# A change to a kernel

A Trainium2 kernel in raw Bass. Each change is traced through the code before it is run; then its result is given, and at the end why.

## The inputs

The reference program's inputs, by name, type and shape:

~~~text
x: float32 [4096, 256]
adj: float32 [4096, 4096]
L0_gnn_W: float32 [256, 256]
L0_gnn_b: float32 [256]
L1_gnn_W: float32 [256, 256]
~~~

## The kernel

This version passes the check below. Parts that the changes do not touch are left out, as marked.

~~~python
from contextlib import ExitStack
import concourse.bass as bass
from concourse import mybir
P = 128
N = 4096
F = 256
T = N // P
C = 4
Q = T // C
W = C * P
CHUNKS = Q * Q
RAW = 3
BYTES = 9
RING = 3
HIDS = 8
BANKS = 8
KT = F // P
G = F + 4
FW = 2 * F + 4
F32 = mybir.dt.float32
F32R = mybir.dt.float32r
U8 = mybir.dt.uint8
U32 = mybir.dt.uint32
ALU = mybir.AluOpType
ACT = mybir.ActivationFunctionType
AXIS = mybir.AxisListType
LN_EPS = 1e-5
EPS = 1e-10
ATANH_MAX = 0.99999988079071044921875
ATANH_TOP = 8.317766166719343
SERIES_BELOW = 0.25
SERIES = [2.0 / (2 * n + 1) for n in range(6)]
FIRST = [(0, 8), (8, 16), (16, 24), (24, 28), (28, 32)]
SECOND = [(0, 8), (8, 16), (16, 24), (24, 28), (28, 32)]
def adj_resnorm(nc, x, x_cols, adj_cols, w0, bias, w1, out):
    x_rows = x.rearrange("(q p c) f -> p q (c f)", p=P, c=C)
    out_rows = out.rearrange("(q p c) f -> q p (c f)", p=P, c=C)
    with ExitStack() as ctx:
        def sb(name, shape, dt=F32):
            return ctx.enter_context(nc.sbuf_tensor(name, shape, dt))
        def sem(name):
            return ctx.enter_context(nc.semaphore(name))
        feats = sb("feats", [P, T, FW], F32R)
        nodes = sb("nodes", [P, T, F])
        wide = sb("wide", [P, T * G])
        ring = sb("ring", [P, RING, C, W], F32R)
        raw = sb("raw", [P, RAW, C, W])
        marks = sb("marks", [P, BYTES, C, W], U8)
        w0_sb = sb("w0_sb", [P, KT, F])
        w1_sb = sb("w1_sb", [P, KT, F])
        bias_sb = sb("bias_sb", [P, F])
        ident = sb("ident", [P, P])
        x1T = sb("x1T", [P, 2, F])
        junk = sb("junk", [P, F])
        deg_parts = sb("deg_parts", [P, T, Q])
        stats = sb("stats", [P, T, 6])
        moments = sb("moments", [P, T, 2])
        spread = sb("spread", [P, 2, T])
        roots = sb("roots", [P, 2, T])
        exponents = sb("exponents", [P, 2, T])
        halves = sb("halves", [P, 2, T])
        pair = sb("pair", [P, 2, T])
        pair_roots = sb("pair_roots", [P, 2, T])
        below = sb("below", [P, T], U32)
        one = {n: sb(n, [P, T]) for n in (
            "deg", "inv_deg", "ratio", "mx_ss", "nom_ss", "u_ss", "x_norm", "v1", "v2", "v3", "arg", "fun",
            "mx_square", "mx_norm", "scale", "gamma1", "coef", "inv_den", "alpha", "den", "u_square", "u_norm",
            "variance", "rstd", "warm")}
        xT = wide[:, 0:T * F].rearrange("p (q k i) -> p q k i", q=Q, k=KT)
        x_again = wide[:, 0:T * F].rearrange("p (t f) -> p t f", t=T)
        mx = x_again
        sums = wide[:, :].rearrange("p (t g) -> p t g", t=T)
        hid = nodes[:, T - HIDS:T, :]
        banks = ctx.enter_context(nc.psum_tensor("banks", [P, BANKS, 512], F32))
        acc = banks[:, 0:C, :]
        p_rows = banks[:, C:C + 2, :]
        p_dense = banks[:, C + 2:C + 4, :]
        w0_landed = sem("w0_landed")
        bias_landed = sem("bias_landed")
        w1_landed = sem("w1_landed")
        xT_landed = [sem(f"xT_landed{q}") for q in range(Q)]
        x_landed = [sem(f"x_landed{g}") for g in range(4)]
        raw_landed = [sem(f"raw_landed{i}") for i in range(RAW)]
        const_ready = sem("const_ready")
        dense_done = sem("dense_done")
        hid_ready = sem("hid_ready")
        hi_done = sem("hi_done")
# ... lines 88 to 90 left out
        chunk_done = sem("chunk_done")
        tile_done = sem("tile_done")
        hi_stored = sem("hi_stored")
        sum_ready = sem("sum_ready")
        x1_ready = sem("x1_ready")
        x1_transposed = sem("x1_transposed")
        x1T_stored = sem("x1T_stored")
        mx_done = sem("mx_done")
        mx_stored = sem("mx_stored")
        scale_ready = sem("scale_ready")
# ... lines 101 to 116 left out
        def _(sp):
            def load_xT(q):
                sp.dma_start(xT[:, q, :, :], x_cols[q]).then_inc(xT_landed[q], 16)
            def load_chunk(n):
                if RAW <= n < CHUNKS + RAW:
                    sp.wait_ge(marked, n - RAW + 1)
                if n >= CHUNKS + RAW:
                    sp.wait_ge(ring_ready, n - RAW + 1)
                sp.dma_start(raw[:, n % RAW, :, :], adj_cols[(n % CHUNKS) // Q, n % Q])\
                    .then_inc(raw_landed[n % RAW], 16)
            sp.dma_start(w0_sb[:, :, :], w0.rearrange("(k p) n -> p k n", p=P)).then_inc(w0_landed, 16)
            load_xT(0)
            sp.dma_start(bias_sb[:, :], bias.rearrange("(a n) -> a n", a=1).broadcast_to((P, F)))\
                .then_inc(bias_landed, 16)
            load_xT(1)
            load_chunk(0)
            load_xT(2)
            load_chunk(1)
            load_xT(3)
            load_chunk(2)
            for q in range(4, Q):
                load_xT(q)
            for n in range(RAW, CHUNKS):
                load_chunk(n)
                if n == 12:
                    sp.wait_ge(dense_done, T)
                    for g in range(4):
                        sp.dma_start(x_again[:, 8 * g:8 * (g + 1), :].rearrange("p (q c) f -> p q (c f)", c=C),
                                     x_rows[:, 2 * g:2 * (g + 1), :]).then_inc(x_landed[g], 16)
                if n == 20:
                    sp.dma_start(w1_sb[:, :, :], w1.rearrange("(k p) n -> p k n", p=P)).then_inc(w1_landed, 16)
            for n in range(CHUNKS, 2 * CHUNKS):
                load_chunk(n)
            for q in range(Q):
                sp.wait_ge(rows_out, C * (q + 1))
                sp.dma_start(out_rows[q], nodes[:, C * q:C * (q + 1), :].rearrange("p c f -> p (c f)"))\
                    .then_inc(out_stored, 16)
            sp.wait_ge(out_stored, 16 * Q)
        @block.gpsimd
        def _(pool):
            pool.memset(ident[:, :], 0.0).then_inc(const_ready, 1)
            pool.wait_ge(const_ready, 1)
            pool.affine_select(out=ident[:, :], in_=ident[:, :], compare_op=ALU.not_equal, fill=1.0, base=0,
                               pattern=[[-1, P]], channel_multiplier=1).then_inc(const_ready, 1)
            pool.memset(exponents[:, 0, :], -0.5)
            pool.memset(exponents[:, 1, :], 0.5)
            pool.memset(halves[:, :, :], 0.5)
            pool.memset(one["warm"][:, :], 0.5)
            pool.memset(feats[:, :, 2 * F + 1:2 * F + 2].bitcast(F32), 1.0)
            pool.memset(feats[:, :, 2 * F + 3:FW].bitcast(F32), 0.0).then_inc(const_ready, 1)
            for t in range(T):
                pool.wait_ge(hi_done, t + 1)
                pool.tensor_tensor(feats[:, t, F:2 * F], hid[:, t % HIDS, :], feats[:, t, 0:F].bitcast(F32),
                                   ALU.subtract).then_inc(split_done, 1)
            class Asked:
                made = 0
            def power(dst, src, exponent):
                Asked.made += 1
                pool.wait_ge(pow_arg, Asked.made)
                pool.tensor_tensor(dst, src, exponent, ALU.pow).then_inc(pow_done, 1)
            def spread_roots(g):
                at = slice(*FIRST[g])
                power(roots[:, :, at], spread[:, :, at], exponents[:, :, at])
            def length(g):
                at = slice(*FIRST[g])
                power(one["mx_norm"][:, at], one["mx_square"][:, at], halves[:, 0, at])
            pool.wait_ge(const_ready, 3)
            spread_roots(0)
            spread_roots(1)
            length(0)
            spread_roots(2)
            length(1)
            spread_roots(3)
            length(2)
            spread_roots(4)
            length(3)
            length(4)
            for g in range(len(SECOND)):
                at = slice(*SECOND[g])
                power(pair_roots[:, :, at], pair[:, :, at], halves[:, :, at])
                power(one["u_norm"][:, at], one["u_square"][:, at], halves[:, 0, at])
                power(one["rstd"][:, at], one["variance"][:, at], exponents[:, 0, at])
        @block.scalar
        def _(act):
            class Asked:
                made, warmed = 0, 0
            def warm(which):
                act.wait_ge(warmed, Asked.warmed) if Asked.warmed else None
                Asked.warmed += 1
                act.activation(one["warm"][:, 1:2], one["warm"][:, 0:1], which).then_inc(warmed, 1)
            def function(at, which, following):
                Asked.made += 1
                act.wait_ge(act_arg, Asked.made)
                act.activation(one["fun"][:, at], one["arg"][:, at], which).then_inc(act_done, 1)
                if following is not None:
                    warm(following)
            def high_part(t):
                act.wait_ge(hid_ready, t + 1)
                act.activation(feats[:, t, 0:F], hid[:, t % HIDS, :], ACT.Copy).then_inc(hi_done, 1)
            def convert(n):
                if n < CHUNKS:
                    act.wait_ge(marked, n + 1)
                    src = marks[:, n % BYTES, :, :]
                else:
                    act.wait_ge(raw_landed[n % RAW], 16 * (n // RAW + 1))
                    src = raw[:, n % RAW, :, :]
                if n >= RING:
                    act.wait_ge(chunk_done, n - RING + 1)
                act.activation(ring[:, n % RING, :, :], src, ACT.Copy).then_inc(ring_ready, 1)
            def wait_tile(b, c):
                if c < C - 1:
                    act.wait_ge(tile_done, (C - 1) * b + c + 1)
                else:
                    act.wait_ge(chunk_done, Q * (b + 1))
            def store_high(b):
                for c in range(C):
                    t = C * b + c
                    wait_tile(b, c)
                    act.activation(nodes[:, t, :], acc[:, c, 0:F], ACT.Copy).then_inc(hi_stored, 1)
            def store_x1T(t):
                act.wait_ge(x1_transposed, t + 1)
                act.wait_ge(mx_done, t - 1) if t > 1 else None
                act.activation(x1T[:, t % 2, :], p_rows[:, t % 2, 0:F], ACT.Copy).then_inc(x1T_stored, 1)
            def store_mx(t):
                act.wait_ge(mx_done, t + 1)
                act.activation(mx[:, t, :], p_dense[:, t % 2, 0:F], ACT.Copy).then_inc(mx_stored, 1)
                act.wait_ge(mx_stored, 2 * t + 1)
                act.activation(junk[:, :], p_dense[:, t % 2, 0:F], ACT.Square,
                               accum_out=one["mx_ss"][:, t:t + 1]).then_inc(mx_stored, 1)
            def middle(first, end):
                for t in range(first, end):
                    store_x1T(t)
                    if t > 0:
                        store_mx(t - 1)
            def high_features(q):
                act.wait_ge(chunk_done, CHUNKS - Q + q + 1)
                for t in range(C * q, C * (q + 1)):
                    act.activation(feats[:, t, 0:F], mx[:, t, :], ACT.Identity, scale=one["scale"][:, t:t + 1])\
                        .then_inc(hi1_done, 1)
            def store_sums(b):
                for c in range(C):
                    t = C * b + c
                    wait_tile(Q + b, c)
                    act.activation(sums[:, t, :], acc[:, c, 0:G], ACT.Copy).then_inc(sums_stored, 1)
                    act.wait_ge(squares_stored, t)
                    act.activation(junk[:, :], acc[:, c, 0:F], ACT.Square,
                                   accum_out=one["nom_ss"][:, t:t + 1]).then_inc(squares_stored, 1)
            def squares(first, end):
                for t in range(first, end):
                    act.wait_ge(square_arg, t + 1)
                    act.wait_ge(u_ss_done, t)
                    act.activation(junk[:, :], sums[:, t, 0:F], ACT.Square,
                                   accum_out=one["u_ss"][:, t:t + 1]).then_inc(u_ss_done, 1)
            act.wait_ge(const_ready, 3)
            for q in range(Q):
                for t in range(C * q, C * (q + 1)):
                    high_part(t)
                if q < RING:
                    convert(q)
            for n in range(RING, CHUNKS - 6):
                convert(n)
                if n % Q == 1 and n > Q:
                    store_high(n // Q - 1)
            convert(CHUNKS - 6)
            warm(ACT.Ln)
            middle(0, 4)
            convert(CHUNKS - 5)
            middle(4, 8)
            store_mx(7)
            convert(CHUNKS - 4)
            function(slice(0, 8), ACT.Ln, ACT.Tanh)
            store_x1T(8)
            middle(9, 12)
            convert(CHUNKS - 3)
            function(slice(0, 8), ACT.Tanh, ACT.Ln)
            middle(12, 16)
            store_mx(15)
            convert(CHUNKS - 2)
            for q in range(2):
                act.wait_ge(scale_ready, 1)
                high_features(q)
            function(slice(8, 16), ACT.Ln, ACT.Tanh)
            store_x1T(16)
            middle(17, 20)
            convert(CHUNKS - 1)
            function(slice(8, 16), ACT.Tanh, ACT.Ln)
            middle(20, 24)
            store_mx(23)
            convert(CHUNKS)
            act.wait_ge(scale_ready, 2)
            high_features(2)
            high_features(3)
            convert(CHUNKS + 1)
            store_high(Q - 1)
            function(slice(16, 24), ACT.Ln, ACT.Tanh)
            store_x1T(24)
            middle(25, 28)
            store_mx(27)
            function(slice(16, 24), ACT.Tanh, ACT.Ln)
            convert(CHUNKS + 2)
            act.wait_ge(scale_ready, 3)
            high_features(4)
            high_features(5)
            convert(CHUNKS + 3)
            function(slice(24, 28), ACT.Ln, ACT.Tanh)
            function(slice(24, 28), ACT.Tanh, ACT.Ln)
            act.wait_ge(scale_ready, 4)
            high_features(6)
            convert(CHUNKS + 4)
            store_x1T(28)
            middle(29, 32)
            store_mx(31)
            convert(CHUNKS + 5)
            function(slice(28, 32), ACT.Ln, ACT.Tanh)
            function(slice(28, 32), ACT.Tanh, ACT.Ln)
            act.wait_ge(scale_ready, 5)
            high_features(7)
            convert(CHUNKS + 6)
            convert(CHUNKS + 7)
            ends = {end // C - 1: g for g, (_, end) in enumerate(SECOND)}
            for b in range(Q):
# ... lines 338 to 357 left out
        def _(pe):
            def hidden(t):
                q, c = divmod(t, C)
                if c == 0:
                    pe.wait_ge(xT_landed[q], 16)
                if t >= BANKS:
                    pe.wait_ge(hid_ready, t - BANKS + 1)
                for k in range(KT):
                    last = pe.matmul(banks[:, t % BANKS, 0:F], xT[:, q, k, c * P:(c + 1) * P], w0_sb[:, k, :],
                                     start=(k == 0), stop=(k == KT - 1))
                last.then_inc(dense_done, 1)
            def chunk0(n):
                b, q = divmod(n, Q)
                pe.wait_ge(ring_ready, n + 1)
                if b == 0:
                    pe.wait_ge(split_done, C * (q + 1))
                for i in range(C):
                    if q == 0:
                        if b == 0:
                            pe.wait_ge(hid_ready, T - BANKS + i + 1)
                        else:
                            pe.wait_ge(sum_ready, C * (b - 1) + i + 1)
                    for c in range(C):
                        last = pe.matmul(acc[:, i, :], ring[:, n % RING, c, i * P:(i + 1) * P],
                                         feats[:, C * q + c, 0:2 * F],
                                         start=(q == 0 and c == 0), stop=(q == Q - 1 and c == C - 1))
                    if q == Q - 1 and i < C - 1:
                        last.then_inc(tile_done, 1)
                return last
            def chunk1(m):
                b, q = divmod(m, Q)
                n = CHUNKS + m
                pe.wait_ge(ring_ready, n + 1)
                if b == 0:
                    pe.wait_ge(feats_ready, q + 1)
                for i in range(C):
                    if q == 0:
                        if b == 0:
                            pe.wait_ge(sum_ready, C * (Q - 1) + i + 1)
                        else:
                            pe.wait_ge(squares_stored, C * (b - 1) + i + 1)
                    for c in range(C):
                        t = C * q + c
                        columns = ring[:, n % RING, c, i * P:(i + 1) * P]
                        pe.matmul(acc[:, i, 0:G], columns, feats[:, t, F:FW],
                                  start=(t == 0), stop=False)
                        last = pe.matmul(acc[:, i, 0:F], columns, feats[:, t, 0:F],
                                         start=False, stop=(t == T - 1))
                    if q == Q - 1 and i < C - 1:
                        last.then_inc(tile_done, 1)
                return last
            def transpose_x1(t):
                pe.wait_ge(x1_ready, t + 1)
                if t > 1:
                    pe.wait_ge(x1T_stored, t - 1)
                for k in range(KT):
                    last = pe.transpose(p_rows[:, t % 2, k * P:(k + 1) * P], nodes[:, t, k * P:(k + 1) * P], ident[:, :])
                last.then_inc(x1_transposed, 1)
            def dense1(t):
                pe.wait_ge(x1T_stored, t + 1)
                if t > 1:
                    pe.wait_ge(mx_stored, 2 * (t - 1))
                for k in range(KT):
                    last = pe.matmul(p_dense[:, t % 2, 0:F], x1T[:, t % 2, k * P:(k + 1) * P], w1_sb[:, k, :],
                                     start=(k == 0), stop=(k == KT - 1))
                last.then_inc(mx_done, 1)
            def middle(first, end):
                for t in range(first, end):
                    transpose_x1(t)
                    if t > first:
                        dense1(t - 1)
                dense1(end - 1)
            pe.wait_ge(w0_landed, 16)
            for t in range(T):
                hidden(t)
            pe.wait_ge(const_ready, 3)
            for n in range(CHUNKS):
                chunk0(n).then_inc(chunk_done, 1)
                if n == CHUNKS - 1 - 6:
                    pe.wait_ge(w1_landed, 16)
                if CHUNKS - 7 <= n < CHUNKS - 1:
                    i = n - (CHUNKS - 7)
                    middle(4 * i, 4 * (i + 1))
            for m in range(CHUNKS):
                chunk1(m).then_inc(chunk_done, 1)
                if m == 0:
                    middle(24, 28)
                if m == 3:
                    middle(28, 32)
        @block.vector
        def _(dve):
            class Steps:
                made = 0
            def link(ins):
                Steps.made += 1
                ins.then_inc(step, 1)
                dve.wait_ge(step, Steps.made)
            class Asked:
                pow, act = 0, 0
            def ask_power():
                Asked.pow += 1
                dve.sem_inc(pow_arg, 1)
                return Asked.pow
            def ask_function():
                Asked.act += 1
                dve.sem_inc(act_arg, 1)
                return Asked.act
            def hidden(t):
                dve.wait_ge(dense_done, t + 1)
                if t >= HIDS:
                    dve.wait_ge(split_done, t - HIDS + 1)
                dve.tensor_tensor(hid[:, t % HIDS, :], banks[:, t % BANKS, 0:F], bias_sb[:, :], ALU.add)\
                    .then_inc(hid_ready, 1)
            def mark(n):
                b, q = divmod(n, Q)
                dve.wait_ge(raw_landed[n % RAW], 16 * (n // RAW + 1))
                if n >= BYTES:
                    dve.wait_ge(ring_ready, n - BYTES + 1)
                for c in range(C):
                    last = dve.tensor_scalar(marks[:, n % BYTES, c, :], raw[:, n % RAW, c, :], 0.0, None,
                                             ALU.not_equal, ALU.add,
                                             accum_out=deg_parts[:, C * q + c, b:b + 1])
                last.then_inc(marked, 1)
            def add_low(b):
                for c in range(C):
                    t = C * b + c
                    dve.wait_ge(hi_stored, t + 1)
                    dve.tensor_tensor(nodes[:, t, :], acc[:, c, F:2 * F], nodes[:, t, :], ALU.add)\
                        .then_inc(sum_ready, 1)
            def degrees():
                dve.wait_ge(marked, CHUNKS)
                link(dve.tensor_reduce(one["deg"][:, :], deg_parts[:, :, :], axis=AXIS.X, op=ALU.add))
                link(dve.reciprocal(one["inv_deg"][:, :], one["deg"][:, :]))
            def statistics(tiles, residual):
                for t in tiles:
                    last = residual(t)
                link(last)
                for t in tiles:
                    last = dve.bn_stats(stats[:, t, :], nodes[:, t, :])
                link(last)
                for t in tiles:
                    last = dve.bn_aggr(moments[:, t, :], stats[:, t, :])
                link(last)
            def residual0(t):
                return dve.scalar_tensor_tensor(out=nodes[:, t, :], in0=nodes[:, t, :],
                                                scalar=one["inv_deg"][:, t:t + 1], in1=x_again[:, t, :],
                                                op0=ALU.mult, op1=ALU.add)
            def spreads(g):
                first, end = FIRST[g]
                at = slice(first, end)
                dve.wait_ge(x_landed[first // 8], 16)
                dve.wait_ge(sum_ready, end)
                statistics(range(first, end), residual0)
                dve.tensor_scalar(spread[:, 1, at], moments[:, at, 1], float(F), 1e-38, ALU.mult, ALU.max)
                link(dve.tensor_scalar(spread[:, 0, at], moments[:, at, 1], LN_EPS, None, ALU.add))
                return ask_power()
            def normalised(g, asked):
                dve.wait_ge(pow_done, asked)
                for t in range(*FIRST[g]):
                    dve.tensor_scalar(nodes[:, t, :], nodes[:, t, :], moments[:, t, 0:1], roots[:, 0, t:t + 1],
                                      ALU.subtract, ALU.mult).then_inc(x1_ready, 1)
            def ask_artanh(at, a):
                def c(n):
                    return one[n][:, at]
                link(dve.tensor_scalar(c("v1"), a, ATANH_MAX, None, ALU.min))
                dve.tensor_scalar(c("v2"), c("v1"), -1.0, 1.0, ALU.mult, ALU.add)
                link(dve.tensor_scalar(c("v3"), c("v1"), 1.0, None, ALU.add))
                link(dve.reciprocal(c("v2"), c("v2")))
                link(dve.tensor_tensor(c("arg"), c("v3"), c("v2"), ALU.mult))
                asked = ask_function()
                dve.tensor_scalar(below[:, at], c("v1"), SERIES_BELOW, None, ALU.is_lt)
                link(dve.tensor_tensor(c("v2"), c("v1"), c("v1"), ALU.mult))
                link(dve.tensor_scalar(c("v3"), c("v2"), SERIES[-1], None, ALU.mult))
                for s in SERIES[-2:0:-1]:
                    link(dve.scalar_tensor_tensor(out=c("v3"), in0=c("v3"), scalar=s, in1=c("v2"),
                                                  op0=ALU.add, op1=ALU.mult))
                link(dve.scalar_tensor_tensor(out=c("v3"), in0=c("v3"), scalar=SERIES[0], in1=c("v1"),
                                              op0=ALU.add, op1=ALU.mult))
                return asked
            def artanh2(at, asked):
                dve.wait_ge(act_done, asked)
                link(dve.copy_predicated(one["fun"][:, at], below[:, at], one["v3"][:, at]))
            def x1_lengths(g):
                at = slice(*FIRST[g])
                xn = one["x_norm"][:, at]
                link(dve.tensor_tensor(xn, roots[:, 1, at], roots[:, 0, at], ALU.mult))
                link(dve.tensor_scalar(xn, xn, EPS, None, ALU.max))
                return ask_artanh(at, xn)
            def x1_ratio(g, asked):
                at = slice(*FIRST[g])
                artanh2(at, asked)
                link(dve.reciprocal(one["v1"][:, at], one["x_norm"][:, at]))
                link(dve.scalar_tensor_tensor(out=one["ratio"][:, at], in0=one["fun"][:, at], scalar=0.5,
                                              in1=one["v1"][:, at], op0=ALU.mult, op1=ALU.mult))
            def mx_lengths(g):
                first, end = FIRST[g]
                at = slice(first, end)
                dve.wait_ge(mx_stored, 2 * end)
                link(dve.tensor_scalar(one["mx_square"][:, at], one["mx_ss"][:, at], EPS * EPS, None, ALU.max))
                return ask_power()
            def weigh(g, asked):
                at = slice(*FIRST[g])
                def c(n):
                    return one[n][:, at]
                dve.wait_ge(pow_done, asked)
                link(dve.tensor_tensor(c("arg"), c("mx_norm"), c("ratio"), ALU.mult))
                tanh = ask_function()
                dve.tensor_scalar(c("v2"), c("mx_norm"), EPS, None, ALU.is_gt)
                link(dve.reciprocal(c("v1"), c("mx_norm")))
                link(dve.tensor_tensor(c("v2"), c("v1"), c("v2"), ALU.mult))
                dve.wait_ge(act_done, tanh)
                link(dve.tensor_tensor(c("v1"), c("fun"), c("v2"), ALU.mult))
                link(dve.tensor_tensor(c("v2"), c("v1"), c("v1"), ALU.mult))
                link(dve.tensor_tensor(c("v2"), c("v2"), c("mx_ss"), ALU.mult))
                link(dve.tensor_scalar(c("v2"), c("v2"), -1.0, 1.0, ALU.mult, ALU.add))
                link(dve.reciprocal(c("v2"), c("v2")))
                link(dve.tensor_scalar(c("v2"), c("v2"), 2.0, 1e-15, ALU.mult, ALU.max))
                dve.tensor_scalar(c("gamma1"), c("v2"), 1.0, None, ALU.subtract).then_inc(step, 1)
                Steps.made += 1
                link(dve.tensor_tensor(c("scale"), c("v1"), c("v2"), ALU.mult))
                dve.sem_inc(scale_ready, 1)
            def low_features(q):
                at = slice(C * q, C * (q + 1))
                dve.wait_ge(chunk_done, CHUNKS - Q + q + 1)
                link(dve.tensor_copy(feats[:, at, 2 * F], one["gamma1"][:, at]))
                dve.tensor_tensor(feats[:, at, 2 * F + 2], one["gamma1"][:, at], feats[:, at, 2 * F].bitcast(F32),
                                  ALU.subtract)
                for t in range(C * q, C * (q + 1)):
                    dve.wait_ge(hi1_done, t + 1)
                    last = dve.scalar_tensor_tensor(out=feats[:, t, F:2 * F], in0=mx[:, t, :],
                                                    scalar=one["scale"][:, t:t + 1],
                                                    in1=feats[:, t, 0:F].bitcast(F32),
                                                    op0=ALU.mult, op1=ALU.subtract)
                last.then_inc(feats_ready, 1)
            dve.wait_ge(bias_landed, 16)
            for q in range(Q):
# ... lines 594 to 596 left out
                    mark(q)
            for n in range(6, CHUNKS):
                mark(n)
                if n % Q == 0 and n >= 2 * Q:
                    add_low(n // Q - 2)
            degrees()
            s0 = spreads(0)
            add_low(Q - 2)
            s1 = spreads(1)
            normalised(0, s0)
            l0 = x1_lengths(0)
            normalised(1, s1)
            x1_ratio(0, l0)
            m0 = mx_lengths(0)
            s2 = spreads(2)
            weigh(0, m0)
            l1 = x1_lengths(1)
            normalised(2, s2)
            x1_ratio(1, l1)
            m1 = mx_lengths(1)
            low_features(0)
            low_features(1)
            s3 = spreads(3)
            weigh(1, m1)
            l2 = x1_lengths(2)
            normalised(3, s3)
            x1_ratio(2, l2)
            m2 = mx_lengths(2)
            low_features(2)
            low_features(3)
            add_low(Q - 1)
            s4 = spreads(4)
            weigh(2, m2)
            l3 = x1_lengths(3)
            normalised(4, s4)
            x1_ratio(3, l3)
            m3 = mx_lengths(3)
            low_features(4)
            low_features(5)
            weigh(3, m3)
            low_features(6)
            l4 = x1_lengths(4)
            x1_ratio(4, l4)
            m4 = mx_lengths(4)
            weigh(4, m4)
            low_features(7)
            def midpoint(g):
                first, end = SECOND[g]
                at = slice(first, end)
                def c(n):
                    return one[n][:, at]
                dve.wait_ge(sums_stored, end)
                dve.wait_ge(squares_stored, end)
# ... lines 650 to 682 left out
            def residual1(t):
                return dve.scalar_tensor_tensor(out=nodes[:, t, :], in0=sums[:, t, 0:F],
                                                scalar=one["coef"][:, t:t + 1], in1=nodes[:, t, :],
                                                op0=ALU.mult, op1=ALU.add)
            def mapped(g):
                first, end = SECOND[g]
                at = slice(first, end)
                def c(n):
                    return one[n][:, at]
# ... lines 692 to 701 left out
                return ask_power()
            def last_norm(g, asked):
                dve.wait_ge(pow_done, asked)
                for t in range(*SECOND[g]):
                    dve.tensor_scalar(nodes[:, t, :], nodes[:, t, :], moments[:, t, 0:1], one["rstd"][:, t:t + 1],
                                      ALU.subtract, ALU.mult).then_inc(rows_out, 1)
# ... lines 708 to 710 left out
_INS = ["x", "adj", "L0_gnn_W", "L0_gnn_b", "L1_gnn_W"]
def kernel(**inputs):
# ... lines 713 to 727 left out
    for name, a in laid.items():
        a = _np.ascontiguousarray(a)
        arrays[f"in_{name}_dram"] = a
        args.append(nc.dram_tensor(f"in_{name}_dram", a.shape, _mybir.dt.from_np(a.dtype), kind="ExternalInput").ap())
    args.append(nc.dram_tensor("out_0_dram", (N, F), F32, kind="ExternalOutput").ap())
# ... lines 733 to 736 left out
~~~

## The check

Each version is built for the chip and then run in the instruction-level simulator with its race detector on. The run must end, and the outputs must be finite and agree with the reference within bounds. A version can fail by a data race, a semaphore race, a deadlock, NaN or inf, wrong values, a read of memory that it has not written, or a refusal by the build. The simulator fills memory that was never written with NaN and refuses most reads of bytes that still belong to an earlier tile.

## Change 1, to the kernel above

~~~diff
--- before.py
+++ after.py
@@ -30,7 +30,8 @@
 ATANH_TOP = 8.317766166719343
 SERIES_BELOW = 0.25
 SERIES = [2.0 / (2 * n + 1) for n in range(6)]
-FIRST = [(0, 8), (8, 16), (16, 24), (24, 28), (28, 32)]
+LENGTHS = [(0, 28), (28, 32)]
+WEIGHTS = [(0, 8), (8, 16), (16, 24), (24, 28), (28, 32)]
 SECOND = [(0, 8), (8, 16), (16, 24), (24, 28), (28, 32)]
 def adj_resnorm(nc, x, x_cols, adj_cols, w0, bias, w1, out):
     x_rows = x.rearrange("(q p c) f -> p q (c f)", p=P, c=C)
@@ -50,7 +51,7 @@
         w1_sb = sb("w1_sb", [P, KT, F])
         bias_sb = sb("bias_sb", [P, F])
         ident = sb("ident", [P, P])
-        x1T = sb("x1T", [P, 2, F])
+        x1T_sb = sb("x1T_sb", [P, 2 * F])
         junk = sb("junk", [P, F])
         deg_parts = sb("deg_parts", [P, T, Q])
         stats = sb("stats", [P, T, 6])
@@ -75,6 +76,7 @@
         acc = banks[:, 0:C, :]
         p_rows = banks[:, C:C + 2, :]
         p_dense = banks[:, C + 2:C + 4, :]
+        x1T = [x1T_sb[:, :], w0_sb[:, :, :].rearrange("p k n -> p (k n)")]
         w0_landed = sem("w0_landed")
         bias_landed = sem("bias_landed")
         w1_landed = sem("w1_landed")
@@ -138,12 +140,13 @@
                 load_xT(q)
             for n in range(RAW, CHUNKS):
                 load_chunk(n)
-                if n == 12:
-                    sp.wait_ge(dense_done, T)
-                    for g in range(4):
-                        sp.dma_start(x_again[:, 8 * g:8 * (g + 1), :].rearrange("p (q c) f -> p q (c f)", c=C),
-                                     x_rows[:, 2 * g:2 * (g + 1), :]).then_inc(x_landed[g], 16)
-                if n == 20:
+                if n >= 24 and n % 6 == 0 and n < 48:
+                    g = (n - 24) // 6
+                    if g == 0:
+                        sp.wait_ge(dense_done, T)
+                    sp.dma_start(x_again[:, 8 * g:8 * (g + 1), :].rearrange("p (q c) f -> p q (c f)", c=C),
+                                 x_rows[:, 2 * g:2 * (g + 1), :]).then_inc(x_landed[g], 16)
+                if n == 50:
                     sp.dma_start(w1_sb[:, :, :], w1.rearrange("(k p) n -> p k n", p=P)).then_inc(w1_landed, 16)
             for n in range(CHUNKS, 2 * CHUNKS):
                 load_chunk(n)
@@ -174,21 +177,19 @@
                 Asked.made += 1
                 pool.wait_ge(pow_arg, Asked.made)
                 pool.tensor_tensor(dst, src, exponent, ALU.pow).then_inc(pow_done, 1)
-            def spread_roots(g):
-                at = slice(*FIRST[g])
+            def spread_roots(q):
+                at = slice(C * q, C * (q + 1))
                 power(roots[:, :, at], spread[:, :, at], exponents[:, :, at])
             def length(g):
-                at = slice(*FIRST[g])
+                at = slice(*WEIGHTS[g])
                 power(one["mx_norm"][:, at], one["mx_square"][:, at], halves[:, 0, at])
             pool.wait_ge(const_ready, 3)
-            spread_roots(0)
-            spread_roots(1)
+            for q in range(Q - 1):
+                spread_roots(q)
             length(0)
-            spread_roots(2)
             length(1)
-            spread_roots(3)
             length(2)
-            spread_roots(4)
+            spread_roots(Q - 1)
             length(3)
             length(4)
             for g in range(len(SECOND)):
@@ -233,21 +234,26 @@
                     t = C * b + c
                     wait_tile(b, c)
                     act.activation(nodes[:, t, :], acc[:, c, 0:F], ACT.Copy).then_inc(hi_stored, 1)
-            def store_x1T(t):
-                act.wait_ge(x1_transposed, t + 1)
-                act.wait_ge(mx_done, t - 1) if t > 1 else None
-                act.activation(x1T[:, t % 2, :], p_rows[:, t % 2, 0:F], ACT.Copy).then_inc(x1T_stored, 1)
-            def store_mx(t):
-                act.wait_ge(mx_done, t + 1)
-                act.activation(mx[:, t, :], p_dense[:, t % 2, 0:F], ACT.Copy).then_inc(mx_stored, 1)
-                act.wait_ge(mx_stored, 2 * t + 1)
-                act.activation(junk[:, :], p_dense[:, t % 2, 0:F], ACT.Square,
-                               accum_out=one["mx_ss"][:, t:t + 1]).then_inc(mx_stored, 1)
-            def middle(first, end):
-                for t in range(first, end):
-                    store_x1T(t)
-                    if t > 0:
-                        store_mx(t - 1)
+            def store_x1T(u):
+                act.wait_ge(x1_transposed, u + 1)
+                if u > 1:
+                    act.wait_ge(mx_done, u - 1)
+                act.activation(x1T[u % 2], p_rows[:, u % 2, :], ACT.Copy).then_inc(x1T_stored, 1)
+            def store_mx(u):
+                act.wait_ge(mx_done, u + 1)
+                act.activation(mx[:, 2 * u:2 * u + 2, :], p_dense[:, u % 2, :].rearrange("p (a f) -> p a f", a=2),
+                               ACT.Copy).then_inc(mx_stored, 1)
+                for h in range(2):
+                    act.wait_ge(mx_stored, 3 * u + h + 1)
+                    act.activation(junk[:, :], p_dense[:, u % 2, h * F:(h + 1) * F], ACT.Square,
+                                   accum_out=one["mx_ss"][:, 2 * u + h:2 * u + h + 1]).then_inc(mx_stored, 1)
+            def middle(q, between):
+                if q > 0:
+                    store_mx(2 * q - 1)
+                store_x1T(2 * q)
+                convert(between)
+                store_x1T(2 * q + 1)
+                store_mx(2 * q)
             def high_features(q):
                 act.wait_ge(chunk_done, CHUNKS - Q + q + 1)
                 for t in range(C * q, C * (q + 1)):
@@ -277,58 +283,41 @@
                 convert(n)
                 if n % Q == 1 and n > Q:
                     store_high(n // Q - 1)
-            convert(CHUNKS - 6)
             warm(ACT.Ln)
-            middle(0, 4)
-            convert(CHUNKS - 5)
-            middle(4, 8)
-            store_mx(7)
-            convert(CHUNKS - 4)
-            function(slice(0, 8), ACT.Ln, ACT.Tanh)
-            store_x1T(8)
-            middle(9, 12)
-            convert(CHUNKS - 3)
-            function(slice(0, 8), ACT.Tanh, ACT.Ln)
-            middle(12, 16)
-            store_mx(15)
-            convert(CHUNKS - 2)
-            for q in range(2):
-                act.wait_ge(scale_ready, 1)
-                high_features(q)
-            function(slice(8, 16), ACT.Ln, ACT.Tanh)
-            store_x1T(16)
-            middle(17, 20)
-            convert(CHUNKS - 1)
-            function(slice(8, 16), ACT.Tanh, ACT.Ln)
-            middle(20, 24)
-            store_mx(23)
-            convert(CHUNKS)
+            for q in range(4):
+                middle(q, CHUNKS - 6 + q)
+            function(slice(*LENGTHS[0]), ACT.Ln, ACT.Tanh)
+            middle(4, CHUNKS - 2)
+            function(slice(*WEIGHTS[0]), ACT.Tanh, None)
+            function(slice(*WEIGHTS[1]), ACT.Tanh, None)
+            act.wait_ge(scale_ready, 1)
+            high_features(0)
+            middle(5, CHUNKS - 1)
             act.wait_ge(scale_ready, 2)
+            high_features(1)
             high_features(2)
+            middle(6, CHUNKS)
+            function(slice(*WEIGHTS[2]), ACT.Tanh, None)
             high_features(3)
+            store_mx(2 * 7 - 1)
             convert(CHUNKS + 1)
             store_high(Q - 1)
-            function(slice(16, 24), ACT.Ln, ACT.Tanh)
-            store_x1T(24)
-            middle(25, 28)
-            store_mx(27)
-            function(slice(16, 24), ACT.Tanh, ACT.Ln)
-            convert(CHUNKS + 2)
             act.wait_ge(scale_ready, 3)
             high_features(4)
+            convert(CHUNKS + 2)
             high_features(5)
+            function(slice(*WEIGHTS[3]), ACT.Tanh, ACT.Ln)
             convert(CHUNKS + 3)
-            function(slice(24, 28), ACT.Ln, ACT.Tanh)
-            function(slice(24, 28), ACT.Tanh, ACT.Ln)
             act.wait_ge(scale_ready, 4)
             high_features(6)
+            function(slice(*LENGTHS[1]), ACT.Ln, ACT.Tanh)
             convert(CHUNKS + 4)
-            store_x1T(28)
-            middle(29, 32)
-            store_mx(31)
+            store_x1T(14)
+            store_x1T(15)
+            store_mx(14)
             convert(CHUNKS + 5)
-            function(slice(28, 32), ACT.Ln, ACT.Tanh)
-            function(slice(28, 32), ACT.Tanh, ACT.Ln)
+            store_mx(15)
+            function(slice(*WEIGHTS[4]), ACT.Tanh, ACT.Ln)
             act.wait_ge(scale_ready, 5)
             high_features(7)
             convert(CHUNKS + 6)
@@ -366,7 +355,7 @@
                     last = pe.matmul(banks[:, t % BANKS, 0:F], xT[:, q, k, c * P:(c + 1) * P], w0_sb[:, k, :],
                                      start=(k == 0), stop=(k == KT - 1))
                 last.then_inc(dense_done, 1)
-            def chunk0(n):
+            def chunk0(n, between):
                 b, q = divmod(n, Q)
                 pe.wait_ge(ring_ready, n + 1)
                 if b == 0:
@@ -381,10 +370,12 @@
                         last = pe.matmul(acc[:, i, :], ring[:, n % RING, c, i * P:(i + 1) * P],
                                          feats[:, C * q + c, 0:2 * F],
                                          start=(q == 0 and c == 0), stop=(q == Q - 1 and c == C - 1))
-                    if q == Q - 1 and i < C - 1:
+                    if i == C - 1:
+                        last.then_inc(chunk_done, 1)
+                    elif q == Q - 1:
                         last.then_inc(tile_done, 1)
-                return last
-            def chunk1(m):
+                    between(i)
+            def chunk1(m, between):
                 b, q = divmod(m, Q)
                 n = CHUNKS + m
                 pe.wait_ge(ring_ready, n + 1)
@@ -403,47 +394,51 @@
                                   start=(t == 0), stop=False)
                         last = pe.matmul(acc[:, i, 0:F], columns, feats[:, t, 0:F],
                                          start=False, stop=(t == T - 1))
-                    if q == Q - 1 and i < C - 1:
+                    if i == C - 1:
+                        last.then_inc(chunk_done, 1)
+                    elif q == Q - 1:
                         last.then_inc(tile_done, 1)
-                return last
-            def transpose_x1(t):
-                pe.wait_ge(x1_ready, t + 1)
-                if t > 1:
-                    pe.wait_ge(x1T_stored, t - 1)
-                for k in range(KT):
-                    last = pe.transpose(p_rows[:, t % 2, k * P:(k + 1) * P], nodes[:, t, k * P:(k + 1) * P], ident[:, :])
+                    between(i)
+            def transpose_x1(u):
+                pe.wait_ge(x1_ready, 2 * u + 2)
+                if u > 1:
+                    pe.wait_ge(x1T_stored, u - 1)
+                for h in range(2):
+                    for k in range(KT):
+                        last = pe.transpose(p_rows[:, u % 2, h * F + k * P:h * F + (k + 1) * P],
+                                            nodes[:, 2 * u + h, k * P:(k + 1) * P], ident[:, :])
                 last.then_inc(x1_transposed, 1)
-            def dense1(t):
-                pe.wait_ge(x1T_stored, t + 1)
-                if t > 1:
-                    pe.wait_ge(mx_stored, 2 * (t - 1))
-                for k in range(KT):
-                    last = pe.matmul(p_dense[:, t % 2, 0:F], x1T[:, t % 2, k * P:(k + 1) * P], w1_sb[:, k, :],
-                                     start=(k == 0), stop=(k == KT - 1))
+            def dense1(u):
+                pe.wait_ge(x1T_stored, u + 1)
+                if u > 1:
+                    pe.wait_ge(mx_stored, 3 * (u - 1))
+                for h in range(2):
+                    for k in range(KT):
+                        last = pe.matmul(p_dense[:, u % 2, h * F:(h + 1) * F],
+                                         x1T[u % 2][:, h * F + k * P:h * F + (k + 1) * P], w1_sb[:, k, :],
+                                         start=(k == 0), stop=(k == KT - 1))
                 last.then_inc(mx_done, 1)
-            def middle(first, end):
-                for t in range(first, end):
-                    transpose_x1(t)
-                    if t > first:
-                        dense1(t - 1)
-                dense1(end - 1)
+            def nothing(i):
+                pass
+            def middle(q):
+                def between(i):
+                    if i < 2:
+                        transpose_x1(2 * q + i)
+                    else:
+                        dense1(2 * q + i - 2)
+                return between
             pe.wait_ge(w0_landed, 16)
             for t in range(T):
                 hidden(t)
             pe.wait_ge(const_ready, 3)
-            for n in range(CHUNKS):
-                chunk0(n).then_inc(chunk_done, 1)
-                if n == CHUNKS - 1 - 6:
-                    pe.wait_ge(w1_landed, 16)
-                if CHUNKS - 7 <= n < CHUNKS - 1:
-                    i = n - (CHUNKS - 7)
-                    middle(4 * i, 4 * (i + 1))
+            for n in range(CHUNKS - Q):
+                chunk0(n, nothing)
+            pe.wait_ge(w1_landed, 16)
+            for q in range(Q - 1):
+                chunk0(CHUNKS - Q + q, middle(q))
+            chunk0(CHUNKS - 1, nothing)
             for m in range(CHUNKS):
-                chunk1(m).then_inc(chunk_done, 1)
-                if m == 0:
-                    middle(24, 28)
-                if m == 3:
-                    middle(28, 32)
+                chunk1(m, middle(Q - 1) if m == 3 else nothing)
         @block.vector
         def _(dve):
             class Steps:
@@ -502,18 +497,17 @@
                 return dve.scalar_tensor_tensor(out=nodes[:, t, :], in0=nodes[:, t, :],
                                                 scalar=one["inv_deg"][:, t:t + 1], in1=x_again[:, t, :],
                                                 op0=ALU.mult, op1=ALU.add)
-            def spreads(g):
-                first, end = FIRST[g]
-                at = slice(first, end)
-                dve.wait_ge(x_landed[first // 8], 16)
-                dve.wait_ge(sum_ready, end)
-                statistics(range(first, end), residual0)
+            def spreads(q):
+                at = slice(C * q, C * (q + 1))
+                dve.wait_ge(x_landed[q // 2], 16)
+                dve.wait_ge(sum_ready, C * (q + 1))
+                statistics(range(C * q, C * (q + 1)), residual0)
                 dve.tensor_scalar(spread[:, 1, at], moments[:, at, 1], float(F), 1e-38, ALU.mult, ALU.max)
                 link(dve.tensor_scalar(spread[:, 0, at], moments[:, at, 1], LN_EPS, None, ALU.add))
                 return ask_power()
-            def normalised(g, asked):
+            def normalised(q, asked):
                 dve.wait_ge(pow_done, asked)
-                for t in range(*FIRST[g]):
+                for t in range(C * q, C * (q + 1)):
                     dve.tensor_scalar(nodes[:, t, :], nodes[:, t, :], moments[:, t, 0:1], roots[:, 0, t:t + 1],
                                       ALU.subtract, ALU.mult).then_inc(x1_ready, 1)
             def ask_artanh(at, a):
@@ -538,25 +532,25 @@
                 dve.wait_ge(act_done, asked)
                 link(dve.copy_predicated(one["fun"][:, at], below[:, at], one["v3"][:, at]))
             def x1_lengths(g):
-                at = slice(*FIRST[g])
+                at = slice(*LENGTHS[g])
                 xn = one["x_norm"][:, at]
                 link(dve.tensor_tensor(xn, roots[:, 1, at], roots[:, 0, at], ALU.mult))
                 link(dve.tensor_scalar(xn, xn, EPS, None, ALU.max))
                 return ask_artanh(at, xn)
             def x1_ratio(g, asked):
-                at = slice(*FIRST[g])
+                at = slice(*LENGTHS[g])
                 artanh2(at, asked)
                 link(dve.reciprocal(one["v1"][:, at], one["x_norm"][:, at]))
                 link(dve.scalar_tensor_tensor(out=one["ratio"][:, at], in0=one["fun"][:, at], scalar=0.5,
                                               in1=one["v1"][:, at], op0=ALU.mult, op1=ALU.mult))
             def mx_lengths(g):
-                first, end = FIRST[g]
+                first, end = WEIGHTS[g]
                 at = slice(first, end)
-                dve.wait_ge(mx_stored, 2 * end)
+                dve.wait_ge(mx_stored, 3 * end // 2)
                 link(dve.tensor_scalar(one["mx_square"][:, at], one["mx_ss"][:, at], EPS * EPS, None, ALU.max))
                 return ask_power()
             def weigh(g, asked):
-                at = slice(*FIRST[g])
+                at = slice(*WEIGHTS[g])
                 def c(n):
                     return one[n][:, at]
                 dve.wait_ge(pow_done, asked)
@@ -597,46 +591,38 @@
                     mark(q)
             for n in range(6, CHUNKS):
                 mark(n)
-                if n % Q == 0 and n >= 2 * Q:
-                    add_low(n // Q - 2)
+                if n % Q == Q - 1 and n >= 2 * Q - 1 and n < CHUNKS - 1:
+                    add_low(n // Q - 1)
             degrees()
-            s0 = spreads(0)
+            asked = spreads(0)
             add_low(Q - 2)
-            s1 = spreads(1)
-            normalised(0, s0)
-            l0 = x1_lengths(0)
-            normalised(1, s1)
-            x1_ratio(0, l0)
+            for q in range(1, Q - 1):
+                following = spreads(q)
+                normalised(q - 1, asked)
+                asked = following
+            normalised(Q - 2, asked)
+            logarithm = x1_lengths(0)
+            x1_ratio(0, logarithm)
             m0 = mx_lengths(0)
-            s2 = spreads(2)
+            m1 = mx_lengths(1)
             weigh(0, m0)
-            l1 = x1_lengths(1)
-            normalised(2, s2)
-            x1_ratio(1, l1)
-            m1 = mx_lengths(1)
+            weigh(1, m1)
             low_features(0)
             low_features(1)
-            s3 = spreads(3)
-            weigh(1, m1)
-            l2 = x1_lengths(2)
-            normalised(3, s3)
-            x1_ratio(2, l2)
             m2 = mx_lengths(2)
             low_features(2)
+            weigh(2, m2)
             low_features(3)
             add_low(Q - 1)
-            s4 = spreads(4)
-            weigh(2, m2)
-            l3 = x1_lengths(3)
-            normalised(4, s4)
-            x1_ratio(3, l3)
+            asked = spreads(Q - 1)
             m3 = mx_lengths(3)
             low_features(4)
+            normalised(Q - 1, asked)
             low_features(5)
             weigh(3, m3)
+            logarithm = x1_lengths(1)
             low_features(6)
-            l4 = x1_lengths(4)
-            x1_ratio(4, l4)
+            x1_ratio(1, logarithm)
             m4 = mx_lengths(4)
             weigh(4, m4)
             low_features(7)
~~~

### Trace

1. The diff, in order.
- Constants: `FIRST` becomes `LENGTHS` = (0,28),(28,32) and `WEIGHTS`, the old five ranges.
- `x1T` becomes a list of two [P,512] views: the new `x1T_sb`, and `w0_sb` flattened.
- SP: the `x_again` loads move to n = 24, 30, 36, 42; the `w1` load moves to n = 50.
- Pool: seven `spread_roots` of four tiles, lengths 0 to 2, `spread_roots(7)`, lengths 3 and 4.
- ACT: `store_x1T` and `store_mx` take tile pairs u = 0..15; `mx_stored` rises by 3 per pair; the sequence is rewritten.
- PE: `chunk0` and `chunk1` take a `between` hook and raise `chunk_done` themselves; transposes and dense products are per pair in p_rows (banks 4, 5) and p_dense (banks 6, 7).
- DVE: `spreads` and `normalised` go by four tiles; `add_low` moves to n % 8 == 7; the main order is rewritten.

2. Constants and space. No printed line after the change still uses `FIRST`; `ends` uses `SECOND`. `x1T_sb` is 2·256 floats, as the old `x1T` was, so space is unchanged.

3. `w0_sb` as a transpose buffer. Can ACT overwrite weights still in use? The only reader is `hidden`, on PE, before all chunks. ACT writes it first in `store_x1T(1)`, after `act.wait_ge(x1_transposed, u + 1)`, raised by a PE transpose issued after every `hidden`. The Trainium skill's TensorE page has matmuls start and complete in program order. PE itself waited on `w0_landed`, so the DMA write is ordered too.

4. SP. (n-24)//6 gives g = 0, 1, 2, 3. The `dense_done` wait, 32, precedes g = 0, and later g follow it on the same queue, so xT is dead. At n = 50 SP needs marked 48, which needs no `w1`; PE waits for `w1_landed` after chunk 55. Closed.

5. `add_low` moved earlier. n = 15 gives b = 0, n = 23 gives b = 1, n = 55 gives b = 5; b = 6 follows `spreads(0)` and b = 7 comes late. Could DVE stall before marks that ACT needs? `add_low(0)` needs hi_stored 4, from `store_high(0)` after `convert(9)`: that wants marked 10 (16 done) and chunk_done 7. `mark(15)` wants ring_ready 7. Chunk 8 waits for sum_ready 1, which then arrives. The last trip: `add_low(5)` after `mark(55)` needs `store_high(5)` after `convert(49)`, marked 50. No cycle.

6. Power order. DVE asks: s0..s6, m0, m1, m2, s7, m3, m4. Pool serves roots 0..6, lengths 0, 1, 2, root 7, lengths 3, 4. The same order, twelve each.

7. Function order. DVE asks: L0, W0, W1, W2, W3, L1, W4. ACT has Ln(0,28), Tanh W0, W1, W2, W3, Ln(28,32), Tanh W4. Equal. Each `fun` range is read through `link` in `x1_ratio` before `weigh` asks for the Tanh that overwrites it; `arg` is rewritten only after `act_done`.

8. Pair counts. `mx_lengths` waits `3 * end // 2`: 12, 24, 36, 42, 48, which is 3 per pair for 4, 8, 12, 14, 16 pairs. `dense1(u)` waits `3 * (u - 1)`, so `store_mx(u-2)` is finished with the bank. `transpose_x1(u)` waits x1T_stored u-1, so bank u%2 has been read. `store_x1T(u)` waits mx_done u-1, so `dense1(u-2)` has read that half. The ACT calls run u = 0; 1,2; 3,4; 5,6; 7,8; 9,10; 11,12; 13; 14; 15, in counter order.

9. junk. The h = 0 Square waits 3u+1 and h = 1 waits 3u+2, so each Square follows the previous one's completion. The first Square of `store_sums` waits squares_stored 0 only; it follows ACT's wait on scale_ready 5, which DVE raised after mx_stored 48. Ordered.

10. PSUM within a bank. In `dense1` the h = 1 start clears the bank's bits, but the h = 0 group has both its matmuls done, and only bits, not data, are cleared. Transposes never accumulate. The open `acc` groups lie in banks 0..3, away from 4..7. Hidden's last reads of banks 4..7 by DVE precede x1_ready. The 512-column reads and the [P,2,256] view of one bank have matching sizes.

11. Deadlock, first trip. PE chunk 56 needs ring_ready 57 and sum_ready 25..28 (`add_low(6)`, needing only `store_high(6)` after chunk 55). After i = 0, `transpose_x1(0)` wants x1_ready 2: `normalised(0)` follows `spreads(1)`, with only Pool waits. `dense1(0)` wants x1T_stored 1, which ACT gives first in `middle(0, 58)`. Then `convert(58)` wants chunk_done 56, already reached; `store_x1T(1)` frees `dense1(1)`.

12. Middle trips. In `middle(q, 58+q)` the convert wants chunk_done 56+q, i.e. chunk 55+q, while PE is in chunk 56+q, which wanted convert 56+q. Consistent. Ln(0,28) needs DVE to reach `x1_lengths(0)`, which needs only x1 and Pool. After `middle(4)`, `store_mx(7)` has given mx_stored 24, so m1 passes and both `weigh(0)` and `weigh(1)` get their Tanh; ACT waits for scale_ready 1 only after both. `low_features(1)` wants hi1_done 8, given by `high_features(1)` after `middle(5)`, which needs nothing from DVE beyond x1_ready 24. `middle(6)` gives mx_stored 36 or more, m2 passes, and DVE's `low_features(2)` wants hi1_done 12, already issued. W2 closes.

13. Last trips. `store_mx(13)` gives 42. `store_high(7)` wants chunk_done 64, and chunk 63 wants `convert(63)`, done in `middle(5)`. DVE then does `low_features(3)`, `add_low(7)`, `spreads(7)`, m3, `low_features(4)` (hi1_done 20), `normalised(7)`, `low_features(5)` (24), W3: ACT has issued `high_features(4)` and `(5)` before its Tanh W3. `convert(67)` wants chunk 64, which wants feats_ready 1 and sum_ready 29..32: present. `convert(68)` wants chunk 65: present. Chunk 67 wants `convert(67)` and feats_ready 4, then frees `store_x1T(14)` and `(15)`. `convert(69)` wants chunk 66. mx_stored 48 lets W4 and scale_ready 5 follow. Nothing waits backwards.

14. Feature overwrites and stale scales. `high_features(q)` waits chunk_done 57+q, the last pass-0 reader of those tiles. Scales: tiles 0..7 from W0, 8..15 from W1 after scale_ready 2, 16..23 from 3, 24..27 from 4, 28..31 from 5. Each `gamma1` read in `low_features` follows its `weigh`. mx overwrites x_again only after x1_ready for those tiles, and `spreads(7)` reads tiles 28..31 while mx has reached tile 27 at most.

15. `chunk_done` and `tile_done`. `if i == C - 1` raises `chunk_done` once per chunk, and `elif q == Q - 1` raises `tile_done` three times per row: the old counts. The hook's instructions touch other banks.

16. Left out: the second half's bodies, whose helpers (`ask_artanh`, `artanh2`) are unchanged.

17. Weighing. The riskiest new access is ACT's write of `w0_sb`, closed by `act.wait_ge(x1_transposed, u + 1)`; the next is the four-engine wait chain, which closes in steps 11 to 13. No fault was found; the forecast is a pass.

Verdict before the run: it passes the check (chance of passing: 88 in 100).

### Result

The version passed the check. It also gave the right result on a Trainium2 chip.

## Why change 1 passed

A near version failed with a data race:

~~~text
PsumBankConflict: PSUM bank conflict (core 0): Activation READ(banks) and the earlier DVE READ(banks) both use PSUM bank 0, partitions 0-31, and nothing orders them: the earlier instruction is DVE instruction #329 and engine Activation is only synchronized with DVE instructions through #288.
Prior Instruction I-5574 : DVE TensorTensor wait:S[hi_stored]>=25 out=[dt.float32@nodes_set+6144:[[8192, 128], [1, 256]]] in=[dt.float32@banks_set+256:[[4096, 128], [1, 256]], dt.float32@nodes_set+6144:[[8192, 128], [1, 256]]] op=AluOpType.add  update:S[sum_ready]++1
[cut]
~~~

From that version to this one:

~~~diff
--- before.py
+++ after.py
@@ -284,5 +284,4 @@
                 if n % Q == 1 and n > Q:
                     store_high(n // Q - 1)
-            store_high(Q - 2)
             warm(ACT.Ln)
             for q in range(4):
~~~

Each row of `acc` banks is read by two engines: ACT in `store_high(b)`, then DVE in `add_low(b)`, which waits `hi_stored` t + 1. The Trainium skill's PSUM page has ScalarE and VectorE reads of one bank × quadrant collide, reads against reads included, so ACT must not return to a bank until DVE has left it.

In this version row 6 is stored once. The loop `for n in range(RING, CHUNKS - 6)` ends at n = 57, where `if n % Q == 1 and n > Q:` gives `store_high(6)`. ACT's next read of bank 0 is `store_high(7)`, waiting `tile_done` 22. PE raises that in chunk 63, after chunk 56 waited `sum_ready` 25, so DVE's add has finished.

The near version had `store_high(Q - 2)`, again row 6, right after that loop. Its `tile_done` wait was already met and no wait named `sum_ready`. The message's DVE instruction waits `hi_stored` >= 25 and writes `nodes` at +6144, which is tile 24: the first add of `add_low(6)`, reading bank 0. The Activation read is likely the repeated copy of tile 24; the message does not print that instruction. Dropping the repeat leaves one ACT read per bank and row.

The trace in hindsight. The forecast was right. Step 11 came nearest, placing `store_high(6)` before `add_low(6)`, but no step checked ACT's next read of an `acc` bank against DVE's read.

Step 6, "twelve each": thirteen; seven roots, three lengths, one root, two lengths.

Step 11, "with only Pool waits": `spreads(1)` also waits `x_landed[0]` and `sum_ready` 8, and `add_low(6)` waits `hi_stored` 25 to 28; all are met.

Step 12, "needs nothing from DVE beyond x1_ready 24": `convert(63)` also waits `marked` 64, already given.

Step 10, "Transposes never accumulate": the skill says so of 1- and 2-byte elements; these are fp32.

Step 16 rested on left-out lines. The pass settles the wait chain, and the chip gave the right result.

To carry over. When an instruction sequence around a loop is rewritten, run the loop's last trip to see what it already does, and check that each PSUM bank × quadrant read by ScalarE and VectorE has a wait ordering every pair of reads made by the two different engines.
